# A change to a kernel

A Trainium2 kernel in raw Bass. Each change is traced through the code before it is run; then its result is given, and at the end why.

## The inputs

From the reference program:

~~~python
kernel_name = 'mk_gnn_resnorm_d4_gnn_r16_9bc49c'
~~~

The reference program's inputs, by name, type and shape:

~~~text
x: float32 [3125, 128]
src: int32 [50000]
dst: int32 [50000]
edge_attr_128: float32 [50000, 128]
edge_weight: float32 [50000]
L0_gnn_W1: float32 [128, 128]
L0_gnn_b1: float32 [128]
L0_gnn_W2: float32 [128, 128]
L0_gnn_b2: float32 [128]
L0_gnn_W3: float32 [128, 128]
L0_gnn_b3: float32 [128]
L1_gnn_weight_l: float32 [128, 128]
L1_gnn_weight_r: float32 [128, 128]
L1_gnn_att: float32 [1, 4, 32]
L1_gnn_bias: float32 [128]
L2_gnn_W_f: float32 [384, 128]
L2_gnn_b_f: float32 [128]
L2_gnn_W_s: float32 [384, 128]
L2_gnn_b_s: float32 [128]
L3_gnn_conv_W: float32 [10, 128, 128]
L3_gnn_conv_b: float32 [10, 128]
L3_gnn_ln_g: float32 [10, 128]
L3_gnn_ln_b: float32 [10, 128]
L3_gnn_res_W: float32 [128, 128]
L3_gnn_res_b: float32 [128]
L3_gnn_res_g: float32 [128]
L3_gnn_res_beta: float32 [128]
~~~

## The kernel

This version passes the check below. Parts that the changes do not touch are left out, as marked.

~~~python
import numpy as np
import concourse.bass as bass
from concourse import mybir
F32 = mybir.dt.float32
I32 = mybir.dt.int32
BF16 = mybir.dt.bfloat16
ALU = mybir.AluOpType
ACT = mybir.ActivationFunctionType
AX = mybir.AxisListType
N = 3125
E = 50000
D = 128
T = 125
NS = N // T
G = 6
NG = -(-N // G)
EB = 512
PARTS = 3
DJ = 25
ER = T
EC = E // ER
# ... lines 22 to 25 left out
class Order:
    def __init__(self, eng, sem):
        self.eng, self.sem, self.n, self.base = eng, sem, 0, 0
    def link(self, ins):
        ins.then_inc(self.sem, 1)
        self.n += 1
        self.eng.wait_ge(self.sem, self.base + self.n)
class Semaphores:
    def __init__(self, nc):
        self.nc, self.taken, self.c, self.stages = nc, [], {}, 0
    def take(self, name):
        self.taken.append(self.nc.alloc_semaphore(name))
        return self.taken[-1]
# ... lines 39 to 47 left out
def dram_scratch(nc):
    return {
        "edges": nc.dram_tensor("edge_list", [E + 128, 4], F32).ap(),
        "adj": nc.dram_tensor("adjacency", [NSP, 128, NS, BW], F32).ap(),
        "dinv": nc.dram_tensor("dinv_row", [N], F32).ap(),
        "h_r": nc.dram_tensor("gat_source_rows", [N, D], F32).ap(),
        "pair_dst": nc.dram_tensor("pair_dst_rows", [KP, 128], BF16).ap(),
        "breaks": nc.dram_tensor("segment_break_rows", [4, KP, 128], BF16).ap(),
        "p_src": nc.dram_tensor("gate_source_rows", [N, 2 * D], F32).ap(),
    }
def constants(nc, c):
    s_c = c["sems"].take("constants_step")
    with nc.Block() as block:
# ... lines 61 to 73 stand in the diff
            o.link(nc.gpsimd.affine_select(out=c["center_w"][:, :], in_=c["center_w"][:, :], compare_op=ALU.not_equal,
                                           fill=1.0 - 1.0 / D, base=0, pattern=[[-1, 128]], channel_multiplier=1))
GC = -(-NG // 128)
EL = 128 - G
NXQ = -(-NS // 4)
SUB = 3
BW = 450
GB = BW // G
NSP = -(-N // BW)
# ... lines 83 to 86 left out
UNITS = [[range(g, min(g + SUB, (b + 1) * GB - (NSP * GB - NG) * (ORDER[b] == NSP - 1)))
          for g in range(b * GB, (b + 1) * GB - (NSP * GB - NG) * (ORDER[b] == NSP - 1), SUB)] for b in range(NSP)]
def edge_lanes(nc, c, d, x_src, x_dst, x_w, x, columns):
    from contextlib import ExitStack
    with ExitStack() as ctx:
        def sb(name, shape, dt=F32):
# ... lines 93 to 107 stand in the diff
        group = sb("own_group_of_place", [128, GC])
        own = sb("own_group", [128, 2, GC])
        ind_i = sb("block_distance_i", [128, GC, NSP], I32)
        ind = sb("block_distance", [128, GC, NSP])
# ... lines 112 to 122 stand in the diff
        lanes = spare[:, 15 * EC:15 * EC + GC * 512].rearrange("p (k e w) -> p k e w", e=128, w=4)
        node_i = sb("self_member_i", [128, GC, G], I32)
        node = sb("self_node", [128, 2, GC, G])
        tile_i = sb("self_tile_i", [128, GC, G], I32)
# ... lines 127 to 135 stand in the diff
        left = sb("edges_left", [128, GC])
        left_over = sb("edges_left_over", [128, GC])
        extra = sb("extra_blocks", [128, GC])
        base = sb("extra_base", [128, GC])
# ... lines 140 to 147 left out
        (s_ld, s_ls, s_lw, s_pad, s_el, s_st, s_ask, s_thr, s_self, s_mask, s_wp, s_v, s_bl, s_cn, s_sr, s_sz, s_ex, s_sm, s_of, s_sh, s_bg,
         s_lt, s_tab, s_p, s_lx, s_xt, s_xc) = (c["sems"].take("lanes_" + n) for n in names)
        s_row = [c["sems"].take(f"search_row_gathered_{k}") for k in range(GC)]
        s_gl = [c["sems"].take(f"lanes_gathered_{k}") for k in range(GC)]
        s_fix = c["sems"].take("lanes_made_local")
        block = ctx.enter_context(nc.Block())
        @block.sync
        def _(sp):
            sp.dma_start(ei[:, 1, :], x_dst.rearrange("(p c) -> p c", p=ER)).then_inc(s_ld, 16)
# ... lines 157 to 174 left out
        def _(pool):
# ... lines 176 to 200 left out
            g.affine_select(out=c["group_steps"][:, k, :], in_=c["group_steps"][:, k, :], compare_op=ALU.not_equal, fill=1.0 - NSP * GB, base=-at, pattern=[[0, 128]],
                            channel_multiplier=1).then_inc(s_mask, 1)
# ... lines 203 to 247 left out
        def _(dve):
# ... lines 249 to 300 left out
            vec.scalar_tensor_tensor(v[:, :], base[:, :], -float(EL), start[:, :], ALU.mult, ALU.add).then_inc(s_of, 1)
            for k in range(GC):
                i = vec.tensor_scalar(begun[:, k, :], c["ramp"][:, 0:UO], base[:, k:k + 1], None, ALU.is_ge)
# ... lines 304 to 306 left out
            for k in range(GC):
                dve.wait_ge(s_gl[k], 16)
                vec.tensor_scalar(lanes[:, k, 0:EL, 1], lanes[:, k, 0:EL, 1], own[:, 1, k:k + 1], None, ALU.subtract).then_inc(s_fix, 1)
def build_adjacency(nc, c, d, stage):
    from contextlib import ExitStack
    with ExitStack() as ctx:
        def sb(name, shape, dt=F32):
            return ctx.enter_context(nc.sbuf_tensor(name, shape, dt))
# ... lines 315 to 322 stand in the diff
        xohr = sb("extra_source_onehot", [128, 128])
        xcell = sb("extra_weighted_cell", [128, CELLS])
        xsum = sb("extra_sum", [128, CELLS])
        steps = sb("extra_edge_ramp", [1, UO])
        e0r = sb("extra_first_edge_f", [1, UO])
        acc = ctx.enter_context(nc.psum_tensor("adjacency_sum", [128, BANKS, 512], F32))
# ... lines 329 to 332 left out
        (s_p, s_oh, s_mm, s_ev, s_om, s_oo, s_omm, s_oc, s_od, s_blk, s_loc, s_dg, s_xs, s_xp, s_xl, s_xv) = (c["sems"].take("build_" + n) for n in names)
        s_st = c["adj_stored"]
# ... lines 335 to 338 left out
        def bounds(eng, b):
            if b == 0:
                eng.wait_ge(s_xl, 1)
# ... lines 342 to 359 left out
                    g.tensor_scalar(xohr[:, 0:T], c["ramp"][:, 0:T], more[:, 0:1], None, ALU.is_equal)
                    wait_alone(pool, c, s_loc, i + 1)
                    g.tensor_scalar(xcell[:, :], c["ramp"][:, 0:CELLS], local[:, 0:1], more[:, 2:3], ALU.is_equal, ALU.mult).then_inc(s_oo, 1)
# ... lines 363 to 382 left out
                vec.tensor_tensor(ohr[:, k, 0:m, 0:T], c["ramp"][:, 0:T].unsqueeze(1).to_broadcast([128, m, T]),
                                  tab[:, 0, g0:g0 + m].unsqueeze(2).to_broadcast([128, m, T]), ALU.is_equal)
                for q, g in enumerate(u):
                    i = vec.tensor_scalar(cell[:, k, q, :], c["ramp"][:, 0:CELLS], tab[:, 1, g:g + 1], tab[:, 2, g:g + 1], ALU.is_equal, ALU.mult)
# ... lines 387 to 391 left out
                    vec.tensor_scalar(steps[:, :], c["ramp"][0:1, 0:UO], float(EL), float(EL), ALU.mult, ALU.add).then_inc(s_xv, 1)
# ... lines 393 to 464 left out
def degrees(nc, c, d, ly):
    from contextlib import ExitStack
    with ExitStack() as ctx:
        sb, pb = scope(nc, ctx)
# ... lines 469 to 475 left out
        s_d, s_v, s_a, s_in, s_n, s_t, s_c, s_st = (c["sems"].take("degree_" + n) for n in (
# ... lines 477 to 486 left out
        def _(act):
# ... lines 488 to 492 left out
            act.wait_ge(s_c, 1)
            act.dma_start(d["dinv"].rearrange("(s r) -> s r", r=T), c["dinv_rows"][:, :]).then_inc(s_st, 16)
            act.wait_ge(s_st, 16)
            act.dma_start(c["dinv_b"][:, :], d["dinv"].unsqueeze(0).to_broadcast([128, N])).then_inc(c["dinv_loaded"], 16)
# ... lines 497 to 508 left out
            o.link(vec.tensor_scalar(z[:, :], z[:, :], -0.5, 1.5, ALU.mult, ALU.add))
            o.link(vec.tensor_tensor(y[:, :], y[:, :], z[:, :], ALU.mult))
            vec.scalar_tensor_tensor(c["dinv_n"][:, :], deg[:, :], 0.0, y[:, :], ALU.is_gt, ALU.mult).then_inc(s_n, 1)
def shared_tensors(nc):
    def sb(name, shape, dt=F32):
# ... lines 514 to 520 stand in the diff
        "lane_passes": sb("pair_passes", [1, 2, KP]), "pair_tile": sb("pair_tile", [1, KP], I32), "pair_node": sb("pair_first_node_i", [1, KP], I32), "pair_edge": sb("pair_first_edge", [1, KP], I32),
        "dinv_n": sb("dinv_nodes", [T, NS]), "dinv_b": sb("dinv_all", [128, N]),
        "x_t": sb("x_t", [128, N]), "h_t": sb("h_t", [128, N]),
    }
# ... lines 525 to 532 left out
def scope(nc, stack):
    def sb(name, shape, dt=F32):
        return stack.enter_context(nc.sbuf_tensor(name, shape, dt))
    def pb(name, shape, dt=F32):
        return stack.enter_context(nc.psum_tensor(name, shape, dt))
    return sb, pb
NU = -(-E // 128)
UTL = -(-NU // 128)
# ... lines 541 to 543 left out
KP = NU + NS - 1
KP += -KP % 32
NPB = KP // PQ
KC = KP // 4
OUTSIDE = 4000
class EdgePath:
# ... lines 550 to 559 stand in the diff
        self.below = sb("units_below", [128, UTL, NS - 1])
        self.after = sb("pairs_up_to_tile", [NS - 1, 1])
        self.passed = sb("tile_passed", [NS - 1, KP])
        self.unit = sb("unit_of_pair", [128, KP])
        self.shift = sb("pair_first_node", [128, KP])
        self.work = sb("path_work", [128, 16 * 128])
        self.pick = self.work[:, 0:UTL * KP].rearrange("p (t k) -> p t k", t=UTL)
# ... lines 567 to 575 stand in the diff
                 "rows_copied", "rows_stored", "shifts_ready", "neighbours_found", "breaks_marked", "breaks_turned", "breaks_scaled", "breaks_along", "breaks_copied", "passes_turned")
        (self.s_ls, self.s_ld, self.s_pad, self.s_rm, self.s_p, self.s_v, self.s_bl, self.s_cn, self.s_ps, self.s_gr, self.s_pk, self.s_sf, self.s_pr,
         self.s_pd, self.s_dl, self.s_tr, self.s_tc, self.s_st, self.s_sh, self.s_nb, self.s_bm, self.s_bt, self.s_bs, self.s_ba, self.s_bc, self.s_pt) = (
            c["sems"].take("path_" + n) for n in names)
        self.o = None
    def loads(self, act):
        cut, mid = 128 * 128 * (UTL - 1), 128 * (E // 128)
        act.wait_ge(self.s_pad, 1)
        for row, x, sem in ((self.dst_i, self.x_dst, self.s_ld), (self.src_i, self.x_src, self.s_ls)):
            act.dma_start(row[:, 0:UTL - 1, :], x[0:cut].rearrange("(t p e) -> p t e", p=128, e=128)).then_inc(sem, 16)
            act.dma_start(row[0:FULL, UTL - 1, :], x[cut:mid].rearrange("(p e) -> p e", e=128)).then_inc(sem, 16)
            act.dma_start(row[FULL:FULL + 1, UTL - 1, 0:LAST], x[mid:E].unsqueeze(0)).then_inc(sem, 16)
    def stores(self, act, n):
        if n == 9:
            act.wait_ge(self.s_tc, 1)
            act.dma_start(self.d["pair_dst"].rearrange("(a k) e -> k a e", a=4), self.dstt[:, :, :]).then_inc(self.s_st, 16)
        if n == 11:
            act.wait_ge(self.s_bc, 1)
            act.dma_start(self.d["breaks"].rearrange("w (a k) e -> k w a e", a=4), self.broken[:, :, :, :]).then_inc(self.s_st, 16)
        if n == 13:
            act.wait_ge(self.s_st, 32)
# ... lines 597 to 614 left out
    def tensor(self, pe, n):
        nc, c, ps = self.nc, self.c, self.ps
        turned = ps[0:KC, 1:3, :].rearrange("k w (a e) -> k w a e", a=4)
        if n == 1:
            pe.wait_ge(self.s_bl, 1)
            for t in range(UTL):
                m = nc.tensor.matmul(ps[0:NS - 1, 0, 0:1], self.below[:, t, :], c["ones"][:, 0:1], start=t == 0, stop=t == UTL - 1)
            m.then_inc(self.s_cn, 1)
        if n == 3:
            pe.wait_ge(self.s_ps, 1)
            nc.tensor.matmul(ps[:, 1, 0:KP], c["ones"][0:NS - 1, :], self.passed[:, :], start=True, stop=True).then_inc(self.s_gr, 1)
        if n == 5:
            pe.wait_ge(self.s_pk, 1)
            for t in range(UTL):
                m = nc.tensor.matmul(ps[:, 2, 0:KP], self.dst_f[:, t, :], self.pick[:, t, :], start=t == 0, stop=t == UTL - 1)
            m.then_inc(self.s_pd, 1)
            pe.wait_ge(self.s_sf, 1)
            for t in range(UTL):
                m = nc.tensor.matmul(ps[:, 0, 0:KP], self.src_f[:, t, :], self.pick[:, t, :], start=t == 0, stop=t == UTL - 1)
            m.then_inc(self.s_pr, 1)
        if n == 7:
            pe.wait_ge(self.s_dl, 2)
            for a in range(4):
                m = nc.tensor.transpose(ps[0:KC, 1, a * 128:(a + 1) * 128], c["pair_dst"][:, a * KC:(a + 1) * KC], c["ident"][:, :])
            m.then_inc(self.s_tr, 1)
            pe.wait_ge(self.s_sh, 1)
            for w, k in enumerate((2, 0)):
                nc.tensor.matmul(ps[:, k, 0:KP], self.step[:, w, :], c["pair_dst"][:, :], start=True, stop=False)
                o, i = ((1, KP), (0, KP - 1)) if w == 0 else ((0, KP - 1), (1, KP))
                m = nc.tensor.matmul(ps[:, k, o[0]:o[1]], self.edge[:, w, :], c["pair_dst"][:, i[0]:i[1]], start=False, stop=True)
            m.then_inc(self.s_nb, 1)
        if n == 9:
            pe.wait_ge(self.s_tc, 1)
            pe.wait_ge(self.s_bm, 2)
            for w in range(2):
                for a in range(4):
                    m = nc.tensor.transpose(turned[:, w, a, :], self.differs[:, w, a * KC:(a + 1) * KC], c["ident"][:, :])
            m.then_inc(self.s_bt, 1)
        if n == 11:
            pe.wait_ge(self.s_bs, 1)
            pe.wait_ge(self.s_ba, 8)
            for w, e in ((0, 127), (1, 0)):
                for a in range(4):
                    m = nc.tensor.matmul(turned[0:1, w, a, 0:KC], self.breaks[:, 2 + w, a, e:e + 1], c["ident"][0:KC, 0:KC], start=True, stop=True)
            m.then_inc(self.s_pt, 1)
    def vector(self, dve, n):
        c, ps, vec, breaks = self.c, self.ps, self.nc.vector, self.breaks
# ... lines 662 to 673 left out
            vec.tensor_scalar(self.passed[:, :], c["ramp"][0:NS - 1, 0:KP], self.after[:, 0:1], None, ALU.is_ge).then_inc(self.s_ps, 1)
        if n == 4:
            dve.wait_ge(self.s_gr, 1)
            self.o.link(vec.tensor_tensor(self.unit[:, :], c["ramp"][:, 0:KP], ps[:, 1, 0:KP], ALU.subtract))
# ... lines 678 to 684 left out
        if n == 6:
# ... lines 686 to 688 left out
            vec.tensor_copy(c["pair_src"][:, :], ps[:, 0, 0:KP]).then_inc(self.s_dl, 1)
        if n == 8:
            dve.wait_ge(self.s_tr, 1)
            vec.tensor_copy(self.dstt[:, :, :].rearrange("k a e -> k (a e)"), ps[0:KC, 1, :]).then_inc(self.s_tc, 1)
            dve.wait_ge(self.s_nb, 1)
            for w, k in enumerate((2, 0)):
                vec.tensor_tensor(self.differs[:, w, :], ps[:, k, 0:KP], c["pair_dst"][:, :], ALU.not_equal).then_inc(self.s_bm, 1)
        if n == 10:
            dve.wait_ge(self.s_bt, 1)
            vec.tensor_scalar(breaks[:, 0:2, :, :].rearrange("k w a e -> k w (a e)"), ps[0:KC, 1:3, :], NEG, None, ALU.mult).then_inc(self.s_bs, 1)
# ... lines 699 to 703 left out
            vec.tensor_copy(self.broken[:, :, :, :], breaks[:, :, :, :]).then_inc(self.s_bc, 1)
        if n == 12:
            dve.wait_ge(self.s_pt, 1)
            vec.tensor_copy(c["lane_passes"][0:1, :, :].rearrange("o w (a k) -> o w a k", a=4), turned[0:1, :, :, 0:KC])
SPANS = [(k, min(BW, N - k)) for k in range(0, N, BW)]
READY = [[s for s in range(NS) if k < (s + 1) * T <= k + n] for k, n in SPANS]
# ... lines 710 to 715 stand in the diff
        self.tag, self.norm, self.weights, self.vectors = tag, norm, weights, vectors
        self.held = 0 if ring is None else HELD
        self.L = L = len(weights)
        self.nv = len(vectors)
        self.w = sb(tag + "_weights", [128, L, D])
        self.rows = sb(tag + "_vector_rows", [self.nv * L, D])
        self.ring = sb(tag + "_adjacency", [128, 2, NS, BW]) if ring is None else ring
        self.s_w = c["sems"].take(tag + "_weights_loaded")
        self.s_a = [c["sems"].take(f"{tag}_adjacency_loaded_{k}") for k in range(2)]
        self.loads = 16 * (L + sum(len(v) for v in vectors))
    def load(self, sp, d, n):
        sp.dma_start(self.ring[:, n % 2, :, :], d["adj"][n % NSP]).then_inc(self.s_a[n % 2], 16)
    def begin(self, eng, d):
        for l in range(self.L):
            eng.dma_start(self.w[:, l, :], self.weights[l]).then_inc(self.s_w, 16)
        for r, v in enumerate(self.vectors):
            for l in range(len(v)):
                eng.dma_start(self.rows[r * self.L + l:r * self.L + l + 1, :], v[l].unsqueeze(0)).then_inc(self.s_w, 16)
        for n in range(self.held, 2):
            self.load(eng, d, n)
class NormTail:
    def __init__(self, nc, c, ctx, tag, other, work=None):
        sb, _ = scope(nc, ctx)
        self.nc, self.c, self.other = nc, c, other
        work = sb(tag + "_work", [128, 3 * BW]) if work is None else work
        self.t = work[:, 0:2 * BW].rearrange("p (k c) -> p k c", k=2)
        self.sq = work[:, 2 * BW:3 * BW]
        self.eps = sb(tag + "_eps", [128, 1])
        (self.s_t, self.s_c, self.s_sq, self.s_vr, self.s_ln, self.s_dv, self.s_o, self.s_e) = (c["sems"].take(f"{tag}_{n}") for n in (
            "sum_ready", "centred", "squares_ready", "variance_ready", "log_ready", "deviation_ready", "out", "eps_ready"))
    def use(self, center, variance):
        self.center, self.variance = center, variance
    def tensor_center(self, pe, j):
        n = SPANS[j][1]
        pe.wait_ge(self.s_t, j + 1)
        if j >= 1:
            pe.wait_ge(self.s_o, j)
        self.nc.tensor.matmul(self.center[:, 0:n], self.c["center_w"][:, :], self.t[:, j % 2, 0:n], start=True, stop=True).then_inc(self.s_c, 1)
    def tensor_variance(self, pe, j):
        n = SPANS[j][1]
        pe.wait_ge(self.s_sq, j + 1)
        self.nc.tensor.matmul(self.variance[:, 0:n], self.c["mean_w"][:, :], self.sq[:, 0:n], start=True, stop=True).then_inc(self.s_vr, 1)
    def scalar(self, act, j):
        n = SPANS[j][1]
        sq = self.sq[:, 0:n]
        self.nc.scalar.preload_act_table_set(LOG_EXP)
        act.wait_ge(self.s_e, 1)
        act.wait_ge(self.s_c, j + 1)
        if j >= 1:
            act.wait_ge(self.s_o, j)
        self.nc.scalar.activation(sq, self.center[:, 0:n], ACT.Square).then_inc(self.s_sq, 1)
        act.wait_ge(self.s_vr, j + 1)
        self.nc.scalar.activation(sq, self.variance[:, 0:n], ACT.Ln, bias=self.eps[:, 0:1]).then_inc(self.s_ln, 1)
        act.wait_ge(self.s_ln, j + 1)
        self.nc.scalar.activation(sq, sq, ACT.Exp, scale=-0.5).then_inc(self.s_dv, 1)
    def vector(self, dve, j):
        c0, n = SPANS[j]
        if j == 0:
            self.nc.vector.memset(self.eps[:, :], EPS).then_inc(self.s_e, 1)
        self.nc.vector.tensor_tensor(self.t[:, j % 2, 0:n], self.other[:, c0:c0 + n], self.c["h_t"][:, c0:c0 + n], ALU.add).then_inc(self.s_t, 1)
        dve.wait_ge(self.s_dv, j + 1)
        self.nc.vector.tensor_tensor(self.c["x_t"][:, c0:c0 + n], self.center[:, 0:n], self.sq[:, 0:n], ALU.mult).then_inc(self.s_o, 1)
class NodesOut:
    def __init__(self, nc, c, ctx, norm, out):
        sb, _ = scope(nc, ctx)
        self.nc, self.c, self.norm, self.out = nc, c, norm, out
        self.rows = sb("out_nodes", [T, 2, WIDE, D])
        self.s_t, self.s_c = (c["sems"].take("out_" + n) for n in ("tiles_turned", "tiles_copied"))
        self.s_st = [c["sems"].take(f"out_stored_{k}") for k in range(2)]
    def use(self, turned):
        self.turned = turned
    def tensor(self, pe, j):
        pe.wait_ge(self.norm.s_o, j + 1)
        if j >= 1:
            pe.wait_ge(self.s_c, j)
        for k, s in enumerate(READY[j]):
            i = self.nc.tensor.transpose(self.turned[0:T, k * D:(k + 1) * D], self.c["x_t"][:, s * T:(s + 1) * T], self.c["ident"][:, :])
        i.then_inc(self.s_t, 1)
    def vector(self, dve, j):
        k = len(READY[j])
        dve.wait_ge(self.s_t, j + 1)
        if j >= 2:
            dve.wait_ge(self.s_st[j % 2], j // 2 * 16)
        self.nc.vector.tensor_copy(self.rows[:, j % 2, 0:k, :].rearrange("r s f -> r (s f)"), self.turned[0:T, 0:k * D]).then_inc(self.s_c, 1)
    def sync(self, sp):
        for j in range(NSP):
            s0, k = READY[j][0], len(READY[j])
            sp.wait_ge(self.s_c, j + 1)
# ... lines 804 to 809 stand in the diff
        sb, pb = scope(nc, ctx)
        self.nc, self.c, self.l = nc, c, l
        self.sum = sb("identity_branch", [128, N])
        self.sq = sb("identity_squares", [128, BW])
        self.normed = sb("identity_normed", [128, BW])
        self.ps = pb("identity_psum", [128, 512])
        (self.s_y, self.s_sq, self.s_vr, self.s_ln, self.s_dv, self.s_nm, self.s_o, self.s_x) = (c["sems"].take("identity_" + n) for n in (
            "multiplied", "squares_ready", "variance_ready", "log_ready", "deviation_ready", "normed", "out", "added"))
    def use(self, w, vecs, eps, variance, L, nv):
        self.w, self.eps, self.variance = w, eps, variance
        self.row = [vecs[:, r * L + self.l:r * L + self.l + 1] for r in range(nv)]
# ... lines 821 to 823 left out
    def tensor_multiply(self, pe, n):
        k = self.at(n)
        if k is not None:
            c0, cols = SPANS[k]
            if k >= 1:
                pe.wait_ge(self.s_nm, k)
            self.nc.tensor.matmul(self.ps[:, 0:cols], self.w[:, self.l, :], self.c["x_t"][:, c0:c0 + cols], start=True, stop=True).then_inc(self.s_y, 1)
    def tensor_variance(self, pe, n):
        k = self.at(n)
        if k is not None:
            cols = SPANS[k][1]
            pe.wait_ge(self.s_sq, k + 1)
            self.nc.tensor.matmul(self.variance[:, 0:cols], self.c["mean_w"][:, :], self.sq[:, 0:cols], start=True, stop=True).then_inc(self.s_vr, 1)
    def scalar_squares(self, act, n):
        k = self.at(n + 1)
        if k is not None:
            cols = SPANS[k][1]
# ... lines 841 to 852 left out
    def scalar_gelu(self, act, n):
        k = self.at(n)
        if k is not None:
            c0, cols = SPANS[k]
            act.wait_ge(self.s_nm, k + 1)
            self.nc.scalar.activation(self.sum[:, c0:c0 + cols], self.normed[:, 0:cols], ACT.Gelu, bias=self.row[2], scale=self.row[1]).then_inc(self.s_o, 1)
    def vector(self, dve, n):
        k = self.at(n)
        if k is not None:
            cols = SPANS[k][1]
            dve.wait_ge(self.s_dv, k + 1)
            if k >= 1:
                dve.wait_ge(self.s_o, k)
            self.nc.vector.scalar_tensor_tensor(self.normed[:, 0:cols], self.ps[:, 0:cols], self.row[0], self.sq[:, 0:cols], ALU.add, ALU.mult).then_inc(self.s_nm, 1)
    def pool(self, pool):
# ... lines 868 to 874 stand in the diff
    with ExitStack() as ctx:
# ... lines 876 to 882 stand in the diff
        op = pb(tag + "_out_psum", [128, 2, 512])
        vp = pb(tag + "_vector_psum", [128, 512])
        if norm:
            yb = sb(tag + "_normed", [128, CM])
# ... lines 887 to 891 left out
        (s_hm, s_hs, s_bs, s_br, s_cs, s_vt, s_bm, s_vec, s_sq, s_vr, s_dv, s_nm, s_ln, s_out, s_e) = (
            c["sems"].take(f"{tag}_{n}") for n in names)
        blocks = [(l, b, SPANS[b][0], SPANS[b][1]) for l in range(depth) for b in range(NSP)]
        ended = (depth - 1) * NSP
        if branch is not None:
            branch.use(w, vecs, eps, mp[:, 0, :], L, nv)
            tail.use(branch.ps, mp[:, 0, :])
# ... lines 899 to 913 stand in the diff
        def _(pool):
            if path is not None:
                path.pool(pool)
            if branch is not None:
                branch.pool(pool)
        @block.tensor
        def _(pe):
            pe.wait_ge(ly.s_w, ly.loads)
            nc.tensor.transpose(vp[:, 0:nv * L], ly.rows[:, :], c["ident"][0:nv * L, 0:nv * L]).then_inc(s_vt, 1)
# ... lines 923 to 936 left out
            def variance(n):
                cols = blocks[n][3]
                pe.wait_ge(s_sq, n + 1)
                nc.tensor.matmul(mp[:, 1, 0:cols], c["mean_w"][:, :], sq[:, 0:cols], start=True, stop=True).then_inc(s_vr, 1)
            multiply(0, 0)
            multiply(0, 1)
            for n, (l, b, _, cols) in enumerate(blocks):
                if n >= ly.held:
                    pe.wait_ge(ly.s_a[n % 2], ((n - ly.held) // 2 + 1) * 16)
                if n >= 2:
                    pe.wait_ge(s_br, n - 1)
                for s in range(NS):
                    if b == 0:
                        for k in range(NSP):
                            if s == READY[k][0]:
# ... lines 952 to 958 stand in the diff
                    if norm and n >= 1 and s == VAR_AT:
                        variance(n - 1)
                    if branch is not None and s == BRANCH_VAR_AT:
                        branch.tensor_variance(pe, n)
                    if n > ended and s == TAIL_AT[norm][0]:
# ... lines 964 to 969 stand in the diff
                        multiply(blocks[n - 1][0] + 1, blocks[n - 1][1])
                m.then_inc(s_bs, 1)
                if path is not None:
                    path.tensor(pe, n)
            if norm:
                variance(len(blocks) - 1)
            if nodes is not None:
# ... lines 977 to 982 stand in the diff
        def _(act):
            if path is not None:
                path.loads(act)
            act.wait_ge(s_vec, 1)
            act.wait_ge(s_e, 1)
            for n, (l, b, c0, cols) in enumerate(blocks):
                row = [vecs[:, r * L + l:r * L + l + 1] for r in range(nv)]
                yk = y[:, n % 2, 0:cols]
                if not norm:
                    act.wait_ge(s_br, n + 1)
                    nc.scalar.activation(c["h_t"][:, c0:c0 + cols], yk, ACT.Relu, bias=row[0]).then_inc(s_out, 1)
# ... lines 994 to 999 stand in the diff
                nc.scalar.activation(sq[:, 0:cols], yk, ACT.Square, bias=row[0]).then_inc(s_sq, 1)
                branch.scalar_squares(act, n)
                branch.scalar_deviation(act, n)
                act.wait_ge(s_vr, n + 1)
                nc.scalar.activation(sq[:, 0:cols], mp[:, 1, 0:cols], ACT.Ln, bias=eps[:, 0:1]).then_inc(s_ln, 1)
                act.wait_ge(s_ln, n + 1)
                nc.scalar.activation(sq[:, 0:cols], sq[:, 0:cols], ACT.Exp, scale=-0.5).then_inc(s_dv, 1)
                act.wait_ge(s_nm, n + 1)
                nc.scalar.activation(c["h_t"][:, c0:c0 + cols], yb[:, 0:cols], ACT.Gelu, bias=row[2], scale=row[1]).then_inc(s_out, 1)
# ... lines 1009 to 1012 left out
        def _(dve):
            vec = nc.vector
            vec.memset(eps[:, :], EPS).then_inc(s_e, 1)
            dve.wait_ge(ly.s_w, ly.loads)
            if norm:
                vec.tensor_reduce(wm[:, 0, :], w[:, :, :], AX.X, ALU.add).then_inc(s_cs, 1)
                dve.wait_ge(s_cs, 1)
                vec.tensor_scalar(wm[:, 1, :], wm[:, 0, :], 1.0 / D, None, ALU.mult).then_inc(s_cs, 1)
                dve.wait_ge(s_cs, 2)
                vec.tensor_tensor(w[:, :, :], w[:, :, :], wm[:, 1, :].unsqueeze(2).to_broadcast([128, L, D]), ALU.subtract).then_inc(s_cs, 1)
# ... lines 1023 to 1025 left out
                vec.tensor_tensor(vecs[:, 0:L], vecs[:, 0:L], mp[:, 0, 0:L], ALU.subtract).then_inc(s_vec, 1)
                dve.wait_ge(s_vec, 1)
            else:
                dve.wait_ge(s_vt, 1)
                vec.tensor_copy(vecs[:, :], vp[:, 0:nv * L]).then_inc(s_vec, 1)
            def scale(l, b):
# ... lines 1032 to 1038 stand in the diff
            if ly.held:
                dve.wait_ge(c["dinv_loaded"], 16)
            for n, (l, b, c0, cols) in enumerate(blocks):
                if n >= 1 and blocks[n - 1][0] + 1 < depth:
# ... lines 1043 to 1047 left out
                vec.tensor_tensor(yk, op[:, n % 2, 0:cols], c["dinv_b"][:, c0:c0 + cols], ALU.mult).then_inc(s_br, 1)
# ... lines 1049 to 1054 left out
                if norm:
                    dve.wait_ge(s_dv, n + 1)
                    if n >= 1:
                        dve.wait_ge(s_out, n)
                    vec.scalar_tensor_tensor(yb[:, 0:cols], yk, vecs[:, l:l + 1], sq[:, 0:cols], ALU.add, ALU.mult).then_inc(s_nm, 1)
                if n >= ended:
                    if n == ended and branch is not None:
# ... lines 1062 to 1067 stand in the diff
def add_and_norm(nc, c, tag, parts, meanwhile=None):
    from contextlib import ExitStack
    with ExitStack() as ctx:
        sb, pb = scope(nc, ctx)
# ... lines 1072 to 1075 left out
        s_v, s_v2, s_sum, s_mn, s_ct, s_sq, s_vr, s_dv, s_out, s_e = (c["sems"].take(f"{tag}_{n}") for n in (
# ... lines 1077 to 1096 left out
            nc.vector.tensor_tensor(c["x_t"][:, c0:c0 + n], t[:, c0:c0 + n], sq[:, b % 2, 0:n], ALU.mult).then_inc(s_out, 1)
# ... lines 1098 to 1121 left out
        def _(dve):
# ... lines 1123 to 1125 left out
            for b, (c0, n) in enumerate(COLS):
                cols = slice(c0, c0 + n)
# ... lines 1128 to 1132 left out
            for b, (c0, n) in enumerate(COLS):
                cols = slice(c0, c0 + n)
# ... lines 1135 to 1139 left out
def node_tables(nc, c, tag, tables, kept=None):
    from contextlib import ExitStack
    with ExitStack() as ctx:
        sb, pb = scope(nc, ctx)
# ... lines 1144 to 1154 left out
        ps = pb(tag + "_psum", [T, 2, per, width])
        s_w, s_v, s_n, s_b, s_mm, s_o, s_st, s_pt, s_rest = (c["sems"].take(f"{tag}_{n}") for n in (
# ... lines 1157 to 1213 left out
                    i = nc.tensor.matmul(ps[:, m % 2, s, :], c["x_t"][:, (s0 + s) * T:(s0 + s + 1) * T], w[:, t, :], start=True, stop=True)
# ... lines 1215 to 1222 left out
def attention(nc, c, d, att, rows, acc):
    from contextlib import ExitStack
    with ExitStack() as ctx:
        sb, pb = scope(nc, ctx)
        HW = HF + 1
        SW = HEADS * HW
        L = PQ * 128
# ... lines 1230 to 1271 left out
         s_fl, s_dp, s_c, s_cc, s_hf, s_tp, s_d, s_k, s_kk, s_sl, s_x, s_w, s_wc, s_msg, s_A, s_rs, s_O) = (c["sems"].take("att_" + n) for n in names)
        s_g = [c["sems"].take(f"att_sources_gathered_{k}") for k in range(HOLD)]
        s_dr = [c["sems"].take(f"att_node_rows_loaded_{k}") for k in range(4)]
        s_bk = [c["sems"].take(f"att_breaks_loaded_{k}") for k in range(3)]
# ... lines 1276 to 1317 left out
        def _(pe):
# ... lines 1319 to 1354 left out
            def weights(s):
# ... lines 1356 to 1564 left out
def attention_out(nc, c, acc, bias, out):
    from contextlib import ExitStack
    with ExitStack() as ctx:
        sb, pb = scope(nc, ctx)
# ... lines 1569 to 1574 left out
        s_ld, s_sm, s_sg, s_si, s_n, s_t, s_c = (c["sems"].take("att_out_" + n) for n in (
# ... lines 1576 to 1611 left out
def gated_conv(nc, c, d, ea, w_f, w_s, rows):
    from contextlib import ExitStack
    with ExitStack() as ctx:
        sb, pb = scope(nc, ctx)
# ... lines 1616 to 1634 left out
        (s_w, s_wn, s_cl, s_oh, s_oht, s_eT, s_et, s_z, s_zr, s_ab, s_ex, s_ln, s_sp, s_gt, s_msg, s_A, s_O) = (
            c["sems"].take("gate_" + n) for n in names)
        s_g = [c["sems"].take(f"gate_sources_gathered_{k}") for k in range(4)]
        s_e = [c["sems"].take(f"gate_edges_loaded_{k}") for k in range(4)]
        s_dr = [c["sems"].take(f"gate_node_rows_loaded_{k}") for k in range(4)]
# ... lines 1640 to 1739 left out
        def _(dve):
# ... lines 1741 to 1752 left out
                vec.tensor_tensor(oh[:, b % 4, :, :], c["ramp"][:, 0:T].unsqueeze(1).to_broadcast([128, PQ, T]),
                                  c["pair_dst"][:, b * PQ:(b + 1) * PQ].unsqueeze(2).to_broadcast([128, PQ, T]), ALU.is_equal).then_inc(s_oh, 1)
# ... lines 1755 to 1796 left out
            dve.wait_ge(s_O, KP)
            vec.tensor_tensor(c["h_t"][:, :], c["h_t"][:, :], odd[:, :], ALU.add)
def graph_network(nc, a, out):
    from contextlib import ExitStack
    c = shared_tensors(nc)
    c["sems"].begin(c)
    d = dram_scratch(nc)
# ... lines 1804 to 1809 stand in the diff
        c["dinv_rows"] = sb("dinv_rows", [NS, T])
        ly = Layers(nc, c, held, "gcn", [a[f"L0_gnn_W{i}"] for i in (1, 2, 3)], [[a[f"L0_gnn_b{i}"] for i in (1, 2, 3)]], False, columns)
        with ExitStack() as ctx:
            sb, _ = scope(nc, ctx)
# ... lines 1814 to 1819 left out
            c["extra_edge_step"] = sb("extra_edge_step", [128, GC])
            c["group_begun"] = sb("group_begun", [128, GC, UO])
            c["group_steps"] = sb("group_steps", [128, GC, 128])
            edge_lanes(nc, c, d, a["src"], a["dst"], a["edge_weight"], a["x"], columns)
# ... lines 1824 to 1837 stand in the diff
    with nc.sbuf_tensor("gate_target_rows", [T, PARTS, NS, 2 * D], BF16) as rows:
        node_tables(nc, c, "gate_tables", [([(wf[0:D, :], (0, D), True), (ws[0:D, :], (D, 2 * D), False)],
                                            [(a["L2_gnn_b_f"], (0, D), True), (a["L2_gnn_b_s"], (D, 2 * D), False)], None),
                                           ([(wf[D:2 * D, :], (0, D), True), (ws[D:2 * D, :], (D, 2 * D), False)], [], d["p_src"])], rows)
        gated_conv(nc, c, d, a["edge_attr_128"], wf, ws, rows)
    c["sems"].end()
    L = a["L3_gnn_conv_W"].shape[0]
    rows = {n: [a["L3_gnn_" + n][l] for l in range(L)] for n in ("conv_W", "conv_b", "ln_g", "ln_b")}
    with ExitStack() as ctx:
        ly = Layers(nc, c, ctx, "deep", rows["conv_W"] + [a["L3_gnn_res_W"]], [rows["conv_b"] + [a["L3_gnn_res_b"]], rows["ln_g"] + [a["L3_gnn_res_g"]],
                                                                              rows["ln_b"] + [a["L3_gnn_res_beta"]]], True)
        add_and_norm(nc, c, "norm2", [c["x_t"], c["x_t"], c["h_t"]], meanwhile=lambda sp: ly.begin(sp, d))
        branch = Residual(nc, c, ctx, L)
        tail = NormTail(nc, c, ctx, "norm3", branch.sum)
        gcn_layers(nc, c, d, ly, tail, branch=branch, nodes=NodesOut(nc, c, ctx, tail, out))
# ... lines 1853 to 1855 left out
def kernel(**inputs):
# ... lines 1857 to 1862 left out
    for name in _INS:
        a = _np.ascontiguousarray(inputs[name])
        if name == 'edge_attr_128':
            rows = _np.zeros((E + EB, D), a.dtype)
# ... lines 1867 to 1874 left out
~~~

## The check

Each version is built for the chip and then run in the instruction-level simulator with its race detector on. The run must end, and the outputs must be finite and agree with the reference within bounds. A version can fail by a data race, a semaphore race, a deadlock, NaN or inf, wrong values, a read of memory that it has not written, or a refusal by the build. The simulator fills memory that was never written with NaN and refuses most reads of bytes that still belong to an earlier tile.

## Change 1, to the kernel above

~~~diff
--- before.py
+++ after.py
@@ -61,13 +61,14 @@
         @block.gpsimd
         def _(pool):
             o = Order(pool, s_c)
-            nc.gpsimd.iota(c["ramp_i"][:, :], [[1, 640]], base=0, channel_multiplier=0)
+            ramp_i = c["h_t"][:, 0:640].bitcast(I32)
+            nc.gpsimd.iota(ramp_i, [[1, 640]], base=0, channel_multiplier=0)
             nc.gpsimd.iota(c["lane_i"][:, :], [[0, 1]], base=0, channel_multiplier=1)
             nc.gpsimd.memset(c["ones"][:, :], 1.0)
             nc.gpsimd.memset(c["ident"][:, :], 0.0)
             nc.gpsimd.memset(c["center_w"][:, :], -1.0 / D)
             o.link(nc.gpsimd.memset(c["mean_w"][:, :], 1.0 / D))
-            o.link(nc.gpsimd.tensor_copy(c["ramp"][:, :], c["ramp_i"][:, :]))
+            o.link(nc.gpsimd.tensor_copy(c["ramp"][:, :], ramp_i))
             o.link(nc.gpsimd.tensor_copy(c["lane"][:, :], c["lane_i"][:, :]))
             o.link(nc.gpsimd.affine_select(out=c["ident"][:, :], in_=c["ident"][:, :], compare_op=ALU.not_equal,
                                            fill=1.0, base=0, pattern=[[-1, 128]], channel_multiplier=1))
@@ -93,15 +94,17 @@
             return ctx.enter_context(nc.sbuf_tensor(name, shape, dt))
         def pb(name, shape, dt=F32):
             return ctx.enter_context(nc.psum_tensor(name, shape, dt))
-        ei = sb("edge_in", [ER, 2, EC], I32)
+        ei = c["h_t"][0:ER, 0:2 * EC].bitcast(I32).rearrange("p (k c) -> p k c", k=2)
+        found = c["h_t"][:, 2 * EC:(2 + GC) * EC].bitcast(I32).rearrange("p (k c) -> p k c", k=GC)
         spare = columns[:, 1, :, :].rearrange("p s c -> p (s c)")
         el = spare[0:ER, 0:4 * EC].rearrange("p (c w) -> p c w", w=4)
         ef, qf, rr, over = (spare[0:ER, k * EC:(k + 2) * EC].rearrange("p (k c) -> p k c", k=2) for k in (4, 6, 8, 10))
         wi, foundf, hits = spare[0:ER, 12 * EC:13 * EC], spare[:, 13 * EC:14 * EC], spare[:, 14 * EC:15 * EC]
         pad = sb("edge_pad", [128, 4])
-        qi = sb("edge_tile_i", [ER, 2, EC], I32)
-        thr_i = sb("group_threshold_i", [128, 128 * GC], I32)
-        thr = sb("group_threshold", [128, 128 * GC])
+        SPARE = 15 * EC + GC * 512
+        qi = spare[0:ER, SPARE:SPARE + 2 * EC].bitcast(I32).rearrange("p (k c) -> p k c", k=2)
+        thr_i = spare[:, SPARE + 2 * EC:SPARE + 2 * EC + 128 * GC].bitcast(I32)
+        thr, below = c["dinv_b"][:, 0:128 * GC], c["dinv_b"][0:ER, 128 * GC:256 * GC]
         own_i = sb("own_place_i", [128, GC], I32)
         place = sb("own_place", [128, GC])
         wraps = sb("own_place_wraps", [128, GC])
@@ -112,11 +115,9 @@
         inside = sb("group_in_blocks", [128, GC, NSP])
         final = sb("block_last_group", [128, GC])
         first = sb("row_first", [ER, 1])
-        below = sb("rows_below", [ER, 128 * GC])
         rowf = sb("search_row_f", [128, GC])
         rowi = sb("search_row_i", [128, GC], I32)
         xn = columns[0:T, 0, :, 0:D]
-        found = sb("search_rows", [128, GC, EC], I32)
         cnt = sb("below_in_row", [128, GC])
         start = sb("group_start", [128, GC])
         start_i = sb("group_start_i", [128, GC], I32)
@@ -127,9 +128,8 @@
         tile = sb("self_tile", [128, GC, G])
         srow = sb("self_row", [128, GC, G])
         sover = sb("self_row_over", [128, GC, G])
-        nxt = sb("next_group", [128, 2, 128])
-        prv = sb("previous_group", [128, 2, 128])
-        earlier = sb("earlier_groups", [128, 128])
+        nxt, prv = (c["dinv_b"][:, (256 + 32 * k) * 8:(288 + 32 * k) * 8].rearrange("p (k e) -> p k e", k=2) for k in range(2))
+        earlier = c["dinv_b"][:, 2560:2688]
         size = sb("group_size", [128, GC])
         more_i = sb("more_blocks_i", [128, GC], I32)
         more = sb("more_blocks", [128, GC])
@@ -315,8 +315,8 @@
         CELLS, RING, BANKS, EXTRA_AT = NS * G, 6, 6, 2
         SPREAD_AT, PLACED_AT, FIRST_AT, LISTED_AT = 6, 13, 14, 21
         tab = c["lane_words"]
-        ohr = sb("source_onehot", [128, RING, SUB, 128])
-        cell = sb("weighted_cell", [128, RING, SUB, CELLS])
+        ohr = c["dinv_b"][:, 0:RING * SUB * 128].rearrange("p (k q r) -> p k q r", k=RING, q=SUB)
+        cell = c["h_t"][:, 0:RING * SUB * CELLS].rearrange("p (k q i) -> p k q i", k=RING, q=SUB)
         more = sb("extra_words", [128, 4])
         local = sb("extra_cell", [128, 1])
         first_cell = sb("extra_first_cell", [128, 1])
@@ -514,7 +514,7 @@
         return nc.alloc_sbuf_tensor(name, shape, dt)
     return {
         "sems": Semaphores(nc),
-        "ramp_i": sb("ramp_i", [128, 640], I32), "ramp": sb("ramp", [128, 640]),
+        "ramp": sb("ramp", [128, 640]),
         "lane_i": sb("lane_i", [128, 1], I32), "lane": sb("lane", [128, 1]),
         "ones": sb("ones", [128, 128]), "ident": sb("ident", [128, 128]), "mean_w": sb("mean_w", [128, 128]), "center_w": sb("center_w", [128, 128]),
         "pair_src": sb("pair_src", [128, KP], I32), "pair_dst": sb("pair_dst_local", [128, KP]),
@@ -550,10 +550,9 @@
     def __init__(self, nc, c, d, ctx, x_src, x_dst):
         sb, pb = scope(nc, ctx)
         self.nc, self.c, self.d, self.x_src, self.x_dst = nc, c, d, x_src, x_dst
-        self.src_i = sb("unit_src_i", [128, UTL, 128], I32)
-        self.dst_i = sb("unit_dst_i", [128, UTL, 128], I32)
-        self.src_f = sb("unit_src", [128, UTL, 128])
-        self.dst_f = sb("unit_dst", [128, UTL, 128])
+        whole = sb("unit_nodes_i", [128, 2, UTL, 128], I32)
+        self.floats = sb("unit_nodes", [128, 2, UTL, 128])
+        self.src_i, self.dst_i, self.src_f, self.dst_f = whole[:, 0, :, :], whole[:, 1, :, :], self.floats[:, 0, :, :], self.floats[:, 1, :, :]
         self.lanes = sb("unit_of_lane", [128, UTL])
         self.ends_i = sb("tile_ends_i", [128, NS - 1], I32)
         self.ends = sb("tile_ends", [128, NS - 1])
@@ -567,9 +566,9 @@
         self.dstt = sb("pair_dst_turned", [KC, 4, 128], BF16)
         self.step = sb("next_lane", [128, 2, 128])
         self.edge = sb("far_lane", [128, 2, 128])
-        self.differs = sb("neighbour_differs", [128, 2, KP])
+        self.differs = whole.ap().rearrange("p k t e -> p (k t e)")[:, 0:2 * KP].bitcast(F32).rearrange("p (k e) -> p k e", k=2)
         self.breaks = self.work[0:KC, :].rearrange("p (w a e) -> p w a e", w=4, a=4)
-        self.broken = sb("breaks_stored", [KC, 4, 4, 128], BF16)
+        self.broken = self.floats.ap().rearrange("p k t e -> p (k t e)")[0:KC, :].bitcast(BF16).rearrange("k (w a e) -> k w a e", w=4, a=4)
         self.ps = pb("path_psum", [128, 3, 512])
         names = ("src_loaded", "dst_loaded", "pads_written", "ramps_ready", "pool_step", "vector_step", "units_compared", "units_counted", "tiles_passed",
                  "pairs_tiled", "picks_ready", "src_ready", "src_picked", "dst_picked", "local_ready", "rows_turned",
@@ -710,6 +709,7 @@
 WIDE = max(len(r) for r in READY)
 VAR_AT, MUL_AT, BRANCH_AT, BRANCH_VAR_AT, NODES_AT = 8, 17, 2, 13, 4
 TAIL_AT = {False: (4, 8), True: (19, 23)}
+TABLES_AT = 19
 class Layers:
     def __init__(self, nc, c, ctx, tag, weights, vectors, norm, ring=None):
         sb, _ = scope(nc, ctx)
@@ -804,6 +804,56 @@
             sp.dma_start(self.out[s0 * T:(s0 + k) * T, :].rearrange("(s r) f -> r s f", r=T), self.rows[:, j % 2, 0:k, :]).then_inc(self.s_st[j % 2], 16)
         for k in range(2):
             sp.wait_ge(self.s_st[k], 16 * len(range(k, NSP, 2)))
+class TablesTail:
+    def __init__(self, nc, c, d, ctx, norm, weights, rows, path):
+        sb, _ = scope(nc, ctx)
+        self.nc, self.c, self.norm, self.weights, self.rows, self.table = nc, c, norm, weights, rows, d["h_r"]
+        self.w = sb("gat_weights", [128, 2 * D])
+        self.rest = path.work[0:T, 3 * BW:3 * BW + WIDE * D].rearrange("r (t f) -> r t f", t=WIDE)
+        self.out = path.floats[0:T, :, :, :]
+        self.room = rows.ap().rearrange("r p s f -> r (p s f)")[:, 0:2 * NS * D].bitcast(F32).rearrange("r (s f) -> r s f", s=NS)
+        self.s_w, self.s_m, self.s_p, self.s_r, self.s_c = (c["sems"].take("gat_" + n) for n in (
+            "weights_loaded", "tiles_multiplied", "parts_ready", "rest_ready", "sources_copied"))
+        self.s_st = [c["sems"].take(f"gat_sources_stored_{k}") for k in range(2)]
+    def use(self, ps):
+        self.target, self.source = ps[0:T, 0, :, :], ps[0:T, 1, :, :]
+    def load(self, eng):
+        for k, w in enumerate(self.weights):
+            eng.dma_start(self.w[:, k * D:(k + 1) * D], w).then_inc(self.s_w, 16)
+    def tensor(self, pe, j):
+        if j == 0:
+            pe.wait_ge(self.s_w, 32)
+        else:
+            pe.wait_ge(self.s_r, 2 * j - 1)
+        pe.wait_ge(self.norm.s_o, j + 1)
+        for t, ps in enumerate((self.target, self.source)):
+            for k, s in enumerate(READY[j]):
+                i = self.nc.tensor.matmul(ps[:, k, :], self.c["x_t"][:, s * T:(s + 1) * T], self.w[:, t * D:(t + 1) * D], start=True, stop=True)
+            i.then_inc(self.s_m, 1)
+    def scalar(self, act, j):
+        s0, n = READY[j][0], len(READY[j])
+        act.wait_ge(self.s_m, 2 * j + 1)
+        self.nc.scalar.copy(self.rows[:, 0, s0:s0 + n, :], self.target[:, 0:n, :]).then_inc(self.s_p, 1)
+        for p in (1, 2):
+            act.wait_ge(self.s_r, 2 * j + p)
+            self.nc.scalar.copy(self.rows[:, p, s0:s0 + n, :], self.rest[:, 0:n, :]).then_inc(self.s_p, 1)
+    def vector(self, dve, j):
+        s0, n = READY[j][0], len(READY[j])
+        dve.wait_ge(self.s_m, 2 * j + 2)
+        if j >= 2:
+            dve.wait_ge(self.s_st[j % 2], j // 2 * 16)
+        self.nc.vector.tensor_copy(self.out[:, j % 2, 0:n, :], self.source[:, 0:n, :]).then_inc(self.s_c, 1)
+        dve.wait_ge(self.s_p, 3 * j + 1)
+        self.nc.vector.tensor_tensor(self.rest[:, 0:n, :], self.target[:, 0:n, :], self.rows[:, 0, s0:s0 + n, :], ALU.subtract).then_inc(self.s_r, 1)
+        dve.wait_ge(self.s_p, 3 * j + 2)
+        self.nc.vector.tensor_tensor(self.rest[:, 0:n, :], self.rest[:, 0:n, :], self.rows[:, 1, s0:s0 + n, :], ALU.subtract).then_inc(self.s_r, 1)
+    def store(self, sp, j):
+        s0, n = READY[j][0], len(READY[j])
+        sp.wait_ge(self.s_c, j + 1)
+        sp.dma_start(self.table[s0 * T:(s0 + n) * T, :].rearrange("(s r) f -> r s f", r=T), self.out[:, j % 2, 0:n, :]).then_inc(self.s_st[j % 2], 16)
+    def stored(self, sp):
+        for k in range(2):
+            sp.wait_ge(self.s_st[k], 16 * len(range(k, NSP, 2)))
 class Residual:
     FROM, EVERY = 8, 3
     def __init__(self, nc, c, ctx, l):
@@ -868,7 +918,7 @@
         for k, (c0, cols) in enumerate(SPANS):
             pool.wait_ge(self.s_o, k + 1)
             self.nc.gpsimd.tensor_tensor(self.sum[:, c0:c0 + cols], self.sum[:, c0:c0 + cols], self.c["x_t"][:, c0:c0 + cols], ALU.add).then_inc(self.s_x, 1)
-def gcn_layers(nc, c, d, ly, tail, path=None, branch=None, nodes=None):
+def gcn_layers(nc, c, d, ly, tail, path=None, branch=None, nodes=None, tables=None):
     from contextlib import ExitStack
     L, tag, norm, w, ring, nv = ly.L, ly.tag, ly.norm, ly.w, ly.ring, ly.nv
     depth = L if branch is None else L - 1
@@ -876,7 +926,7 @@
         sb, pb = scope(nc, ctx)
         CM = BW
         vecs = sb(tag + "_vectors", [128, nv * L])
-        h = sb(tag + "_scaled_nodes", [T, 2, NS, D])
+        h = [sb(tag + "_scaled_nodes", [T, NS, D]), sb(tag + "_scaled_nodes_odd", [T, NS, D]) if tables is None else tables.room]
         y = sb(tag + "_aggregate", [128, 2, CM])
         eps = sb(tag + "_eps", [128, 1])
         hp = pb(tag + "_node_psum", [128, 2, WIDE, D])
@@ -899,15 +949,24 @@
             nodes.use(vp)
         else:
             tail.use(path.ps[:, 0, :], path.ps[:, 1, :])
+            tables.use(hp)
         block = ctx.enter_context(nc.Block())
         @block.sync
         def _(sp):
+            if tables is not None:
+                tables.load(sp)
             if ly.held:
                 for k in range(2):
                     sp.wait_ge(c["adj_stored"][k], 16 * len(range(1 - k, NSP, 2)))
             for n in range(2, len(blocks)):
                 sp.wait_ge(s_bs, n - 1)
                 ly.load(sp, d, n)
+                if tables is not None and n >= ended + 4:
+                    tables.store(sp, n - ended - 4)
+            if tables is not None:
+                for j in range(len(blocks) - ended - 4, NSP):
+                    tables.store(sp, j)
+                tables.stored(sp)
             if nodes is not None:
                 nodes.sync(sp)
         @block.gpsimd
@@ -952,7 +1011,7 @@
                                 pe.wait_ge(s_hs, l * NSP + k + 1)
                                 if l == 0 and k + 2 < NSP:
                                     multiply(0, k + 2)
-                    m = nc.tensor.matmul(op[:, n % 2, 0:cols], h[:, l % 2, s, :], ring[0:T, n % 2, s, 0:cols],
+                    m = nc.tensor.matmul(op[:, n % 2, 0:cols], h[l % 2][:, s, :], ring[0:T, n % 2, s, 0:cols],
                                          start=s == 0, stop=s == NS - 1)
                     if branch is not None and s == BRANCH_AT:
                         branch.tensor_multiply(pe, n)
@@ -964,6 +1023,8 @@
                         tail.tensor_center(pe, n - ended - 1)
                     if n > ended and s == TAIL_AT[norm][1]:
                         tail.tensor_variance(pe, n - ended - 1)
+                    if tables is not None and n > ended and s == TABLES_AT:
+                        tables.tensor(pe, n - ended - 1)
                     if nodes is not None and n > ended + 1 and s == NODES_AT:
                         nodes.tensor(pe, n - ended - 2)
                     if n >= 1 and s == MUL_AT and blocks[n - 1][0] + 1 < depth:
@@ -977,6 +1038,8 @@
                 nodes.tensor(pe, NSP - 2)
             tail.tensor_center(pe, NSP - 1)
             tail.tensor_variance(pe, NSP - 1)
+            if tables is not None:
+                tables.tensor(pe, NSP - 1)
             if nodes is not None:
                 nodes.tensor(pe, NSP - 1)
         @block.scalar
@@ -994,6 +1057,7 @@
                     path.stores(act, n)
                     if n >= ended:
                         tail.scalar(act, n - ended)
+                        tables.scalar(act, n - ended)
                     continue
                 nc.scalar.preload_act_table_set(LOG_EXP)
                 act.wait_ge(s_br, n + 1)
@@ -1032,7 +1096,7 @@
                 m = l * NSP + b
                 s0, k = READY[b][0], len(READY[b])
                 dve.wait_ge(s_hm, m + 1)
-                vec.tensor_tensor(h[:, l % 2, s0:s0 + k, :], hp[0:T, m % 2, 0:k, :],
+                vec.tensor_tensor(h[l % 2][:, s0:s0 + k, :], hp[0:T, m % 2, 0:k, :],
                                   c["dinv_n"][:, s0:s0 + k].unsqueeze(2).to_broadcast([T, k, D]), ALU.mult).then_inc(s_hs, 1)
             for b in range(NSP):
                 scale(0, b)
@@ -1062,6 +1126,8 @@
                         dve.wait_ge(branch.s_x, NSP)
                     dve.wait_ge(s_out, n + 1)
                     tail.vector(dve, n - ended)
+                    if tables is not None:
+                        tables.vector(dve, n - ended)
             if nodes is not None:
                 for j in (NSP - 2, NSP - 1):
                     nodes.vector(dve, j)
@@ -1804,6 +1870,8 @@
     constants(nc, c)
     c["adj_stored"] = [c["sems"].take(f"adjacency_columns_stored_{k}") for k in range(2)]
     c["dinv_loaded"] = c["sems"].take("dinv_loaded")
+    target = ExitStack()
+    rows = target.enter_context(nc.sbuf_tensor("gat_target_rows", [T, PARTS, NS, D], BF16))
     with ExitStack() as held:
         sb, _ = scope(nc, held)
         columns = sb("adjacency_columns", [128, 2, NS, BW])
@@ -1824,14 +1892,13 @@
             build_adjacency(nc, c, d, columns)
             degrees(nc, c, d, ly)
         path = EdgePath(nc, c, d, held, a["src"], a["dst"])
-        gcn_layers(nc, c, d, ly, NormTail(nc, c, held, "norm0", c["x_t"], path.work), path=path)
+        norm = NormTail(nc, c, held, "norm0", c["x_t"], path.work)
+        gcn_layers(nc, c, d, ly, norm, path=path, tables=TablesTail(nc, c, d, held, norm, (a["L1_gnn_weight_l"], a["L1_gnn_weight_r"]), rows, path))
     c["sems"].end()
     with nc.sbuf_tensor("attention_sums", [T, 2, NS, HEADS * (HF + 1)], F32) as acc:
-        with nc.sbuf_tensor("gat_target_rows", [T, PARTS, NS, D], BF16) as rows:
-            node_tables(nc, c, "gat_tables", [([(a["L1_gnn_weight_l"], (0, D), False)], [], None),
-                                              ([(a["L1_gnn_weight_r"], (0, D), False)], [], d["h_r"])], rows)
-            attention(nc, c, d, a["L1_gnn_att"], rows, acc)
+        attention(nc, c, d, a["L1_gnn_att"], rows, acc)
         attention_out(nc, c, acc, a["L1_gnn_bias"], c["h_t"])
+    target.close()
     add_and_norm(nc, c, "norm1", [c["x_t"], c["h_t"]])
     c["sems"].end()
     wf, ws = a["L2_gnn_W_f"], a["L2_gnn_W_s"]
~~~

### Trace

1. The diff, in order.
- `constants`: `ramp_i` becomes `h_t[:, 0:640]` bitcast.
- `edge_lanes`: `ei`, `found` go into `h_t`; `qi`, `thr_i` into `spare`; `thr`, `below`, `nxt`, `prv`, `earlier` into `dinv_b`.
- `build_adjacency`: `ohr` into `dinv_b`, `cell` into `h_t`.
- `EdgePath`: one `whole` and one `floats`; `differs` overlays `whole`, `broken` overlays `floats`.
- `TablesTail` is new: semaphores `s_w s_m s_p s_r s_c s_st[2]`, views `rest`, `out`, `room`, PSUM `hp`.
- `gcn_layers`: `h` becomes two tensors, the odd one being `tables.room`; tables calls go on sync, PE, ACT and DVE.
- `graph_network`: `rows` is allocated early, the `node_tables` call for gat is removed, `target.close()` is added.

2. Ranges. NG=521, GC=5, EC=400, so `ei` takes h_t columns 0..800 and `found` 800..2800, under 3125. `SPARE` = 6000+2560 = 8560; `qi` runs to 9360 and `thr_i` to 10000, under NS*BW = 11250 and past `lanes`, which ends at 8560. In `dinv_b`: `thr` 0..640, `below` 640..1280, `nxt` 2048..2304, `prv` 2304..2560, `earlier` 2560..2688. All are disjoint. `cell` needs 18*150 = 2700 columns, `ohr` 18*128 = 2304. Both fit.

3. Are h_t and dinv_b free that early? Each stage is its own `nc.Block()`. In the constants, `o.link(... tensor_copy(c["ramp"]..., ramp_i))` waits for the copy before the chain goes on. The printed write of `dinv_b` is the ACT DMA in `degrees`, a later stage than `build_adjacency`; `h_t` is first written for real by the Relu of `gcn_layers`. The bodies of the edge stages are mostly left out; no printed line conflicts.

4. `EdgePath` overlays. NU=391, UTL=4, KP=416, KC=104. `differs` uses 832 of 1024 columns of `whole`; `broken` uses 2048 bf16, exactly 1024 fp32 columns. `differs` is written at n=8 after `dve.wait_ge(self.s_nb, 1)`. PE raised s_nb at n=7, after its n=5 matmuls, which waited s_pk and s_sf, the latter named "src_ready" and guarding the float source rows; the integers are spent by then. `broken` is written at n=10 after s_bt, from PE at n=9; `src_f` and `dst_f` have their last PE read at n=5, and PE matmuls complete in program order per the Trainium skill's TensorE page. No overlap in time is left.

5. Does `out` (on `floats`) overwrite `broken` while its store reads it? ended = 14. ACT at n=13 does `act.wait_ge(self.s_st, 32)`, then at n=14 issues the Relu that makes s_out 15; DVE passes `dve.wait_ge(s_out, n + 1)` = 15 before `tables.vector(0)`. The store has landed. `rest` is work columns 1350..1862 of 2048, clear of NormTail's 0..1350; the reads of `breaks` by PE at n=11 precede s_pt, awaited by DVE at n=12.

6. `room`: 6400 bf16 bitcast to 3200 fp32 = 25*128, parts 0 and 1 of `rows`. It holds layer 1's nodes, read by matmuls n=7..13. ACT first writes `rows` after `wait_ge(self.s_m, 1)`, which PE raises during n=15. PE's in-order completion closes that WAR. Layers 0 and 2 share `h[0]`, as they did under `l % 2`.

7. PSUM `hp`: 4*128*4 = 2048 bytes per slot, one bank each. Is multiply(2,6) still in slot 0 when tables.tensor(0) writes? That multiply is issued at n=14, s=17; then PE waits `s_hs, l * NSP + k + 1` = 21 at s=21 (READY[6][0]=21), so DVE has evacuated it before n=15. Later, ACT reads the target bank after s_m 2j+1 while PE writes the other bank. DVE reads source after s_m 2j+2, then target only after `s_p, 3*j+1`, i.e. after ACT's copy. PE's next write waits `s_r` 2j-1 and `s_o` j+1, the latter raised on DVE after all of tables.vector(j-1). No two engines meet in a bank.

8. Handshake over `rest`, j=0: s_p 1, subtract, s_r 1, ACT copies part 1, s_p 2, subtract in place, s_r 2, ACT copies part 2, s_p 3. j=1's first subtract waits s_p 4, past ACT's last read. The in-place RAW on DVE goes through ACT's semaphore. At j=6 the waits are s_p 19 and 20, s_r 13 and 14, s_m 13 and 14; the totals match (21, 14, 14).

9. Deadlock, n=15: PE does center at s=4, variance at s=8, then waits s_o 1 at s=19. DVE at n=14 gives s_t 1, and after s_dv 1 gives s_o 1, so PE proceeds; DVE then waits s_m 2, which PE supplies. PE at n=16 wants s_br 15, already given. DVE at n=16, tables.vector(2), waits s_st[0] 16: store(0) is issued by sync at n=18 after s_bs 17, that is PE n=16 done, which needs only DVE n=14 and n=15 work. j=3: store(1) at sync n=19 after s_bs 18; PE n=17 needs s_o 3 and s_r 3, both raised by DVE before it gets to j=3. j=4: store(2) at sync n=20 after s_bs 19; PE n=18 needs s_o 4 and s_r 5, from DVE n=17. Does a store delay a load PE needs? store(1) precedes load 20 and waits s_c 2, met during n=16. Stores 3..6 come after the loop. The tail does center(6), variance(6), tables.tensor(6) with s_r 11 and s_o 7. No cycle.

10. Semaphores on DMAs: s_w gets two +16 and one wait of 32. On s_st[k], store(j) cannot start before DVE waited for store(j-2), so one transfer is in flight per semaphore; `stored` waits 64 and 48. The DRAM rows are complete before attention.

11. Values: target uses weight_l, source weight_r, as the removed call kept and stored them. READY sizes 3,4,3,4,4,3,4 cover 25 tiles; the tiles of span j end at or below its end, so x_t is ready at s_o j+1. Split is bf16 of value, residual, residual. ACT copy and DVE subtract read one PSUM tensor each; reads from PSUM may have any dtype.

12. Space. `rows` adds 19200 bytes. Lanes stage saves 3200+3200+2560*3+8000+1024*2+512+2560 = 27200. Build saves 9216+10800+2560 = 22576. Gcn saves 12800+3328+4096+2560 = 22784 against 19200+1024 = 20224. Each is smaller than before. Allocation nests last-in first-out: `rows` precedes `held` and `acc` and closes after both.

13. Weighing: no fault found. The riskiest new access is ACT's write of `rows` over `room`, closed by `act.wait_ge(self.s_m, 2 * j + 1)`; next is `out` over `broken`, closed by the s_st 32 and s_out chain. What remains open is the use of h_t, dinv_b and `spare` in lines left out. The forecast is that the version passes.

Verdict before the run: it passes the check (chance of passing: 82 in 100).

### Result

The version passed the check. It also gave the right result on a Trainium2 chip.

## Why change 1 passed

A near version failed with a data race:

~~~text
PsumBankConflict: PSUM bank conflict (core 0): Activation READ(gcn_node_psum) and the earlier DVE READ(gcn_node_psum) both use PSUM bank 3, partitions 0-31, and nothing orders them: the earlier instruction is DVE instruction #858 and engine Activation is only synchronized with DVE instructions through #857.
Prior Instruction I-5354 : DVE TensorCopy wait:S[gat_tiles_multiplied]>=1 out=[dt.float32@unit_nodes_set:[[1024, 125], [1, 256]]] in=[dt.float32@gcn_node_psum_set+128:[[1024, 125], [256, 2], [1, 128]]] 
[cut]
~~~

From that version to this one:

~~~diff
--- before.py
+++ after.py
@@ -817,8 +817,5 @@
         self.s_st = [c["sems"].take(f"gat_sources_stored_{k}") for k in range(2)]
     def use(self, ps):
-        self.ps = ps[0:T, :, :, :].rearrange("r a t f -> r a (t f)")
-        self.both = self.ps.rearrange("r a (b w) -> r a b w", b=2)
-    def halves(self, j, a):
-        return [(k, 2 * k, min(2 * k + 2, len(READY[j])), self.both[:, k, 0:min(2, len(READY[j]) - 2 * k), a * D:(a + 1) * D]) for k in range(2)]
+        self.target, self.source = ps[0:T, 0, :, :], ps[0:T, 1, :, :]
     def load(self, eng):
         for k, w in enumerate(self.weights):
@@ -830,13 +827,12 @@
             pe.wait_ge(self.s_r, 2 * j - 1)
         pe.wait_ge(self.norm.s_o, j + 1)
-        for k, s in enumerate(READY[j]):
-            i = self.nc.tensor.matmul(self.ps[:, k // 2, (k % 2) * 2 * D:(k % 2 + 1) * 2 * D], self.c["x_t"][:, s * T:(s + 1) * T], self.w[:, :], start=True, stop=True)
-        i.then_inc(self.s_m, 1)
+        for t, ps in enumerate((self.target, self.source)):
+            for k, s in enumerate(READY[j]):
+                i = self.nc.tensor.matmul(ps[:, k, :], self.c["x_t"][:, s * T:(s + 1) * T], self.w[:, t * D:(t + 1) * D], start=True, stop=True)
+            i.then_inc(self.s_m, 1)
     def scalar(self, act, j):
         s0, n = READY[j][0], len(READY[j])
-        act.wait_ge(self.s_m, j + 1)
-        for _, a, b, ps in self.halves(j, 0):
-            i = self.nc.scalar.copy(self.rows[:, 0, s0 + a:s0 + b, :], ps)
-        i.then_inc(self.s_p, 1)
+        act.wait_ge(self.s_m, 2 * j + 1)
+        self.nc.scalar.copy(self.rows[:, 0, s0:s0 + n, :], self.target[:, 0:n, :]).then_inc(self.s_p, 1)
         for p in (1, 2):
             act.wait_ge(self.s_r, 2 * j + p)
@@ -844,14 +840,10 @@
     def vector(self, dve, j):
         s0, n = READY[j][0], len(READY[j])
-        dve.wait_ge(self.s_m, j + 1)
+        dve.wait_ge(self.s_m, 2 * j + 2)
         if j >= 2:
             dve.wait_ge(self.s_st[j % 2], j // 2 * 16)
-        for _, a, b, ps in self.halves(j, 1):
-            i = self.nc.vector.tensor_copy(self.out[:, j % 2, a:b, :], ps)
-        i.then_inc(self.s_c, 1)
+        self.nc.vector.tensor_copy(self.out[:, j % 2, 0:n, :], self.source[:, 0:n, :]).then_inc(self.s_c, 1)
         dve.wait_ge(self.s_p, 3 * j + 1)
-        for _, a, b, ps in self.halves(j, 0):
-            i = self.nc.vector.tensor_tensor(self.rest[:, a:b, :], ps, self.rows[:, 0, s0 + a:s0 + b, :], ALU.subtract)
-        i.then_inc(self.s_r, 1)
+        self.nc.vector.tensor_tensor(self.rest[:, 0:n, :], self.target[:, 0:n, :], self.rows[:, 0, s0:s0 + n, :], ALU.subtract).then_inc(self.s_r, 1)
         dve.wait_ge(self.s_p, 3 * j + 2)
         self.nc.vector.tensor_tensor(self.rest[:, 0:n, :], self.rest[:, 0:n, :], self.rows[:, 1, s0:s0 + n, :], ALU.subtract).then_inc(self.s_r, 1)
~~~

The easiest place to break was PSUM `hp`, where ACT and DVE evacuate the same tiles at once. Here `self.target, self.source = ps[0:T, 0, :, :], ps[0:T, 1, :, :]` gives each table its own slot: 4*128 fp32 = 2048 bytes, one bank. ACT's copy reads the target bank after `s_m` 2j+1, and DVE's copy reads the source bank after 2j+2. DVE first reads the target bank after `dve.wait_ge(self.s_p, 3 * j + 1)`, raised by ACT's copy. PE refills target only after `s_r` 2j-1.

The near version packed both tables of a tile side by side, so each bank held target and source columns. ACT's `halves(j, 0)` copies and DVE's `halves(j, 1)` copies both waited for `s_m` j+1, and neither waited for the other. The message shows the DVE TensorCopy with `S[gat_tiles_multiplied]>=1`, input offset +128, and reports two READs of bank 3, partitions 0-31, unordered. The ACT instruction is not printed; likely it is the `halves(j, 0)` copy into `rows`.

The deciding rule is in the message, and the Trainium skill's PSUM page agrees: two engines on one bank and quadrant collide, reads against reads at disjoint columns included. The near version was not run on a chip.

The trace in hindsight. The forecast was right. Step 7 decided it: "ACT reads the target bank after s_m 2j+1 while PE writes the other bank", with DVE held back by `s_p`. Step 9 has one false attribution: "PE n=18 needs s_o 4 and s_r 5, from DVE n=17". Only `s_o` 4 comes from n=17; `s_r` 5 = 2*2+1 is raised by `tables.vector(2)` at n=16, so the finding of no cycle stands. Steps 2 to 4 rested partly on left-out lines: other uses of `h_t`, `dinv_b` and `spare`, and the last integer reads in `EdgePath`, inferred from the name "src_ready". The pass settles these for the checker; the chip result was also right.

To carry over. When ScalarE and VectorE both evacuate a matmul result from PSUM, check whether their reads share a bank and quadrant: disjoint columns do not help, so each engine needs its own bank or quadrant, or an ordering such as a semaphore between the two reads.
